# A change to a kernel

A Trainium2 kernel in raw Bass. Each change is traced through the code before it is run; then its result is given, and at the end why.

## The inputs

From the reference program:

~~~python
kernel_name = 'mk_seq_postln_d2_jaxref_r8_a2d4ea'
~~~

The reference program's inputs, by name, type and shape:

~~~text
L0_attn_x: float32 [8, 256, 256]
L0_attn_W_in: float32 [1024, 256]
L0_attn_conv_w: float32 [512, 1, 4]
L0_attn_conv_b: float32 [512]
L0_attn_W_out: float32 [256, 512]
L0_attn_W_mlp1: float32 [1024, 256]
L0_attn_W_mlp2: float32 [256, 1024]
L0_ffn_gate_w: float32 [32, 256]
L0_ffn_Wg: float32 [32, 256, 96]
L0_ffn_Wu: float32 [32, 256, 96]
L0_ffn_Wd: float32 [32, 96, 256]
L0_ffn_cWg: float32 [16, 256, 128]
L0_ffn_cWu: float32 [16, 256, 128]
L0_ffn_cWd: float32 [16, 128, 256]
L1_attn_Wq: float32 [256, 2048]
L1_attn_bq: float32 [2048]
L1_attn_Wk: float32 [256, 512]
L1_attn_bk: float32 [512]
L1_attn_Wv: float32 [256, 512]
L1_attn_bv: float32 [512]
L1_attn_Wo: float32 [2048, 256]
L1_attn_bo: float32 [256]
L1_ffn_gate_weight: float32 [16, 256]
L1_ffn_gate_up_weights: float32 [16, 352, 256]
L1_ffn_down_weights: float32 [16, 256, 176]
L1_ffn_shared_gate_up: float32 [704, 256]
L1_ffn_shared_down: float32 [256, 352]
~~~

## The kernel

This version passes the check below. Parts that the changes do not touch are left out, as marked.

~~~python
from contextlib import ExitStack
import numpy as np
import concourse.bass as bass
from concourse import mybir
ALU = mybir.AluOpType
ACT = mybir.ActivationFunctionType
AX_X = mybir.AxisListType.X
F32 = mybir.dt.float32
F32R = mybir.dt.float32r
BF16 = mybir.dt.bfloat16
U32 = mybir.dt.uint32
P = 128
D = 256
DC = D // P
N_TOK = 8 * 256
SEQ = 256
BLK = 512
N_BLK = N_TOK // BLK
BPH = 2
N_HALF = N_BLK // BPH
TT = BLK // P
D_IN = 512
CT = D_IN // P
TAPS = 4
D_MLP = 4 * D
MT = D_MLP // P
E0, I0, C0, IC0 = 32, 96, 16, 128
E1, I1, IS1 = 16, 176, 352
TILES_L = E0 * I0 // P
TILES_S = C0 * IC0 // P
H1 = E1 * I1 + IS1
TILES_1 = -(-H1 // P)
TILES_0 = TILES_L + TILES_S
NE = 32
SMALL = 0.05
HEADS, DH, KV = 16, 128, 4
GRP = HEADS // KV
SCALE = float(1.0 / np.sqrt(np.float32(DH)))
EPS = 1e-5
TINY = 1e-24 / D
def build_program(nc, xT, w_mix, conv_wb, gw0, gw1, moe_w, sel, w_att, att_b, ident_d, outT):
    with ExitStack() as keep:
        stack = [keep]
        def sb(name, shape, dt=F32):
            return stack[-1].enter_context(nc.sbuf_tensor(name, shape, dt))
        def sem(name):
            return keep.enter_context(nc.semaphore(name))
        xh = sb("xh", [P, DC, N_TOK], F32R)
        xl = sb("xl", [P, DC, N_TOK], F32R)
        ident = sb("ident", [P, P])
        ident_r = sb("ident_r", [P, P], F32R)
        ident_b = sb("ident_b", [P, P], BF16)
        mean_w = sb("mean_w", [P, P])
        eps_c = sb("eps_c", [P, 1])
        iota_f = sb("iota_f", [P, NE])
        ln_r = [sb(f"ln_r{i}", [P, DC, BLK]) for i in range(2)]
        ln_sq = sb("ln_sq", [P, DC, BLK])
        ln_sum = sb("ln_sum", [P, BLK])
        ln_std = sb("ln_std", [P, BLK])
        convw = sb("convw", [P, CT, TAPS + 1])
        attb = sb("attb", [P, HEADS + KV + KV + DC])
# ... lines 62 to 64 left out
        raw = [sb(f"raw{i}", [P, 1024]) for i in range(2)]
        with ExitStack() as phase:
            stack.append(phase)
            W_MIX = DC * 2 * D_IN + CT * D + DC * D_MLP + MT * D
            mixh = sb("mixh", [P, W_MIX], F32R)
            mixl = sb("mixl", [P, W_MIX], F32R)
# ... lines 71 to 85 left out
            NR = 3
# ... lines 87 to 89 left out
        W_ATT = DC * HEADS * DH + 2 * DC * KV * DH + HEADS * D
        atth = sb("atth", [P, W_ATT], F32R)
        attl = sb("attl", [P, W_ATT], F32R)
        with ExitStack() as phase:
            stack.append(phase)
            WT = 3 * D
# ... lines 96 to 104 left out
            HT = BPH * TT
# ... lines 106 to 138 left out
        ps = keep.enter_context(nc.psum_tensor("ps", [P, 8, BLK], F32))
        STAT = 7
        def f32(ap):
            return ap.bitcast(F32)
        def cols(b):
            return bass.ds(b * BLK, BLK)
        const_in = sem("const_in")
        const_ready = sem("const_ready")
        raw_in = [sem("raw_in0"), sem("raw_in1")]
        raw_hi = sem("raw_hi")
        raw_lo = sem("raw_lo")
# ... lines 150 to 190 left out
        g_dif = sem("g_dif")
        g_exp = sem("g_exp")
        g_part = sem("g_part")
        g_tr = sem("g_tr")
        g_cwt = sem("g_cwt")
        w_in = [sem("w_in0"), sem("w_in1")]
        w_hi = sem("w_hi")
        w_lo = sem("w_lo")
        seed_mm = sem("seed_mm")
        e_g = sem("e_g")
        e_u = sem("e_u")
        e_c = sem("e_c")
        e_dn = sem("e_dn")
# ... lines 204 to 229 left out
        o_lo = sem("o_lo")
        y_mm = sem("y_mm")
        store = sem("store")
        RAWW = 1024
        N_RAW_A = W_MIX // RAWW
        N_RAW_C = W_ATT // RAWW
        raw_dst = [(mixh, mixl, c * RAWW) for c in range(N_RAW_A)] + [(atth, attl, c * RAWW) for c in range(N_RAW_C)]
        def raw_load(sp, c):
            if c >= 2:
                sp.wait_ge(raw_lo, c - 1)
            src = w_mix[:, c * RAWW:(c + 1) * RAWW] if c < N_RAW_A else w_att[:, (c - N_RAW_A) * RAWW:(c - N_RAW_A + 1) * RAWW]
            sp.dma_start(raw[c % 2][:], src).then_inc(raw_in[c % 2], 16)
        def raw_split_hi(eng, copy, c):
            eng.wait_ge(raw_in[c % 2], 16 * (c // 2 + 1))
            h, _, o = raw_dst[c]
            copy(h[:, o:o + RAWW], raw[c % 2][:]).then_inc(raw_hi, 1)
        def raw_split_lo(eng, sub, c):
            eng.wait_ge(raw_hi, c + 1)
            h, l, o = raw_dst[c]
            sub(l[:, o:o + RAWW], raw[c % 2][:], f32(h[:, o:o + RAWW])).then_inc(raw_lo, 1)
        o_in, o_out, o_m1 = 0, DC * 2 * D_IN, DC * 2 * D_IN + CT * D
        o_m2 = o_m1 + DC * D_MLP
        def w_in_t(w, c, ot):
            return w[:, o_in + c * 2 * D_IN + ot * P:o_in + c * 2 * D_IN + (ot + 1) * P]
        def w_out_t(w, c, m):
            return w[:, o_out + c * D + m * P:o_out + c * D + (m + 1) * P]
        def w_m1_t(w, c, j):
            return w[:, o_m1 + c * D_MLP + j * P:o_m1 + c * D_MLP + (j + 1) * P]
        def w_m2_t(w, c, m):
            return w[:, o_m2 + c * D + m * P:o_m2 + c * D + (m + 1) * P]
# ... lines 260 to 262 left out
        def w_q_t(w, c, h):
            return w[:, o_q + c * HEADS * DH + h * DH:o_q + c * HEADS * DH + (h + 1) * DH]
        def w_k_t(w, c, k):
            return w[:, o_k + c * KV * DH + k * DH:o_k + c * KV * DH + (k + 1) * DH]
        def w_v_t(w, c):
            return w[:, o_v + c * KV * DH:o_v + (c + 1) * KV * DH]
        def w_o_t(w, h, m):
            return w[:, o_o + h * D + m * P:o_o + h * D + (m + 1) * P]
        def product(out, terms, first=True, last=True):
            n = 0
            for (ah_, al_), (bh_, bl_) in terms:
                for a, b in ((ah_, bh_), (ah_, bl_), (al_, bh_)):
                    mm = nc.tensor.matmul(out, a, b, start=first and n == 0, stop=last and n == 3 * len(terms) - 1,
                                          skip_group_check=True)
                    n += 1
            return mm
        block = keep.enter_context(nc.Block())
        @block.sync
        def _(sp):
# ... lines 282 to 291 left out
                raw_load(sp, c)
            with sp.Fori(1, N_BLK) as b:
                sp.wait_ge(r_h[0], b)
                sp.dma_start(a_x[:], xT[:, :, cols(b)]).then_inc(ax_in, 16)
                sp.wait_ge(n_r, b)
                sp.dma_start(a_xr[:], xT[:, :, cols(b)]).then_inc(axr_in, 16)
            def tile_loads(g, t, s):
                sp.dma_start(wraw[s][:], moe_w[t]).then_inc(w_in[s], 16)
                sp.dma_start(selt[s][:], sel[t]).then_inc(w_in[s], 16)
            sp.wait_ge(n_xl, N_BLK)
            for half in range(N_HALF):
                if half == 0:
                    for s in range(2):
                        tile_loads(s, s, s)
                else:
                    for s in range(2):
                        g = half * TILES_0 + s
                        sp.wait_ge(e_c, BPH * (g - 1))
                        tile_loads(g, s, s)
                with sp.Fori(1, TILES_0 // 2) as i:
                    for s in range(2):
                        g = half * TILES_0 + 2 * i + s
                        t = sp.snap(2 * i + s)
                        sp.wait_ge(e_c, BPH * (g - 1))
                        tile_loads(g, t, s)
                if half == 0:
                    for c in range(N_RAW_A, N_RAW_A + N_RAW_C):
                        raw_load(sp, c)
            sp.wait_ge(n_xl, 2 * N_BLK)
            with sp.Fori(0, N_BLK) as b:
                sp.wait_ge(n_xl, b + 2 * N_BLK)
                sp.dma_start(f32(xbh[:]), f32(xh[:, :, cols(b)])).then_inc(xb_in, 16)
                sp.dma_start(f32(xbl[:]), f32(xl[:, :, cols(b)])).then_inc(xb_in, 16)
            sp.wait_ge(n_xl, 3 * N_BLK)
            base = N_HALF * TILES_0
            for half in range(N_HALF):
                n_pairs = TILES_1 // 2
                for s in range(2):
                    g = base + half * TILES_1 + s
                    if half:
                        sp.wait_ge(e_c, BPH * (g - 1))
                    tile_loads(g, TILES_0 + s, (half * TILES_1 + s) % 2)
                with sp.Fori(1, n_pairs) as i:
                    for s in range(2):
                        g = base + half * TILES_1 + 2 * i + s
                        t = sp.snap(TILES_0 + 2 * i + s)
                        sp.wait_ge(e_c, BPH * (g - 1))
                        tile_loads(g, t, (half * TILES_1 + s) % 2)
                g = base + half * TILES_1 + TILES_1 - 1
                sp.wait_ge(e_c, BPH * (g - 1))
                tile_loads(g, TILES_0 + TILES_1 - 1, (half * TILES_1 + TILES_1 - 1) % 2)
            for b in range(N_BLK):
                sp.wait_ge(n_xn, 3 * N_BLK + b + 1)
                sp.dma_start(outT[:, :, b * BLK:(b + 1) * BLK], ln_r[b % 2][:]).then_inc(store, 16)
            sp.wait_ge(store, 16 * N_BLK)
        @block.gpsimd
        def _(pool):
            def rms_sum(i, b):
                pool.wait_ge(r_sq[i], b + 1)
                nc.gpsimd.tensor_tensor(rsum[i][:], rsq[i][:, 0], rsq[i][:, 1], ALU.add).then_inc(r_sum[i], 1)
            def ln_pool(k, r, later=True):
                if later:
                    pool.wait_ge(n_stat, 2 * k)
                pool.wait_ge(n_r, k + 1)
                nc.gpsimd.tensor_tensor(ln_sum[:], ln_r[r][:, 0], ln_r[r][:, 1], ALU.add).then_inc(n_sum, 1)
                pool.wait_ge(n_sq, k + 1)
                nc.gpsimd.tensor_tensor(ln_sum[:], ln_sq[:, 0], ln_sq[:, 1], ALU.add).then_inc(n_sum, 1)
            with pool.Fori(0, N_BLK) as b:
                rms_sum(0, b)
                for ct in range(CT):
                    pool.wait_ge(y_hi, b * CT + ct + 1)
                    nc.gpsimd.tensor_tensor(yl[:, ct], yt[:], f32(yh[:, ct]), ALU.subtract).then_inc(y_lo, 1)
                pool.wait_ge(axr_in, b * 16 + 16)
                pool.wait_ge(x1_done, b + 1)
                nc.gpsimd.tensor_tensor(a_xr[:], a_xr[:], a_x1[:], ALU.add).then_inc(x01_done, 1)
                rms_sum(1, b)
                ln_pool(b, 0, later=False)
            def tile_lo(g, s):
                pool.wait_ge(w_hi, g + 1)
                nc.gpsimd.tensor_tensor(wl[s][:], wraw[s][:], f32(wh[s][:]), ALU.subtract).then_inc(w_lo, 1)
            def raw_all(cs):
                for c in cs:
                    raw_split_hi(pool, nc.gpsimd.tensor_copy, c)
                    raw_split_lo(pool, lambda o, a, b_: nc.gpsimd.tensor_tensor(o, a, b_, ALU.subtract), c)
            for half in range(N_HALF):
                with pool.Fori(0, TILES_0 // 2) as i:
                    for s in range(2):
                        tile_lo(half * TILES_0 + 2 * i + s, s)
                for q in range(BPH):
                    ln_pool(N_BLK + half * BPH + q, q)
                if half == 0:
                    raw_all(range(N_RAW_A, N_RAW_A + N_RAW_C))
            with pool.Fori(0, N_BLK) as b:
                ln_pool(2 * N_BLK + b, 0)
            base = N_HALF * TILES_0
            for half in range(N_HALF):
                with pool.Fori(0, TILES_1 // 2) as i:
                    for s in range(2):
                        tile_lo(base + half * TILES_1 + 2 * i + s, (half * TILES_1 + s) % 2)
                tile_lo(base + half * TILES_1 + TILES_1 - 1, (half * TILES_1 + TILES_1 - 1) % 2)
                for q in range(BPH):
                    ln_pool(3 * N_BLK + half * BPH + q, q)
        @block.scalar
        def _(act):
            act.wait_ge(const_in, 5 * 16)
            nc.scalar.copy(gwh[:], gwr[:]).then_inc(const_ready, 1)
            nc.scalar.copy(ident_r[:], ident[:]).then_inc(const_ready, 1)
            nc.scalar.copy(ident_b[:], ident[:]).then_inc(const_ready, 1)
            for c in range(N_RAW_A):
                raw_split_hi(act, nc.scalar.copy, c)
            def rms_act(i, b, x):
                nc.scalar.activation(rsq[i][:], x[:], ACT.Square).then_inc(r_sq[i], 1)
                act.wait_ge(r_floor[i], b + 1)
                nc.scalar.activation(rrt[i][:], rrt[i][:], ACT.Sqrt).then_inc(r_root[i], 1)
                act.wait_ge(r_h[i], b + 1)
                nc.scalar.copy(hh[i][:], rsq[i][:]).then_inc(r_hh[i], 1)
            def ln_act(k, r, b, to_x=True):
                act.wait_ge(n_xc, k + 1)
                nc.scalar.activation(ln_sq[:], ln_r[r][:], ACT.Square).then_inc(n_sq, 1)
                act.wait_ge(n_stat, 2 * k + 2)
                nc.scalar.activation(ln_std[:], ps[:, STAT], ACT.Sqrt, bias=eps_c[:]).then_inc(n_std, 1)
                if to_x:
                    act.wait_ge(n_xn, k + 1)
                    nc.scalar.copy(xh[:, :, cols(b)], ln_r[r][:]).then_inc(n_xh, 1)
            with act.Fori(0, N_BLK) as b:
                act.wait_ge(ax_in, b * 16 + 16)
                rms_act(0, b, a_x)
                def xz_ev(ct):
                    act.wait_ge(xp_mm, b * CT + ct + 1)
                    nc.scalar.copy(xp[ct % 2][:, :, TAPS - 1:], ps[:, 4 + ct % 2].rearrange("p (a t) -> p a t", a=2)).then_inc(xp_ev, 1)
                    act.wait_ge(z_mm, b * CT + ct + 1)
                    nc.scalar.activation(sz[ct % 2][:], ps[:, 6], ACT.Silu).then_inc(z_ev, 1)
                def xc_act(ct):
                    act.wait_ge(conv_tap, (b * CT + ct + 1) * TAPS)
                    nc.scalar.activation(sxc[:], cacc[ct % 2][:].rearrange("p a t -> p (a t)"), ACT.Silu).then_inc(xc_silu, 1)
                def y_act(ct):
                    act.wait_ge(y_prod, b * CT + ct + 1)
                    nc.scalar.copy(yh[:, ct], yt[:]).then_inc(y_hi, 1)
                for ct in range(CT + 1):
                    if ct < CT:
# ... lines 432 to 442 left out
                ln_act(b, 0, b)
            def routing_act(u, layer):
                act.wait_ge(g_dif, u + 1)
                nc.scalar.activation(ex[:], ex[:], ACT.Exp).then_inc(g_exp, 1)
                if layer == 0:
                    nc.scalar.activation(sc[:], lg[:], ACT.Exp, scale=-1.0).then_inc(g_exp, 1)
            def tile_hi(g, s):
                act.wait_ge(w_in[s], 32 * (slot_uses(g, s) + 1))
                act.wait_ge(e_dn, BPH * (g - 1)) if not isinstance(g, int) or g >= 2 else None
                nc.scalar.copy(wh[s][:], wraw[s][:]).then_inc(w_hi, 1)
            def step_silu(n, q):
                act.wait_ge(e_g, n + 1)
                nc.scalar.activation(sg[q][:], ps[:, 4], ACT.Silu).then_inc(e_sg, 1)
            def step_hi(n, q):
                act.wait_ge(e_t2, n + 1)
                nc.scalar.copy(ah[q][:], t2[q][:]).then_inc(e_ah, 1)
            def tile_act(g, s):
                tile_hi(g, s)
                for q in range(BPH):
                    step_silu(BPH * g + q, q)
                    step_hi(BPH * g + q, q)
            def half_end_act(k0, done, b0, bias=None, to_x=True):
                act.wait_ge(e_dn, done)
                for q in range(BPH):
                    nc.scalar.copy(ln_r[q][:], ps[:, 2 * q:2 * q + 2]).then_inc(n_r, 1)
                for q in range(BPH):
                    ln_act(k0 + q, q, b0 + q, to_x)
            for half in range(N_HALF):
                routing_act(half, 0)
                for s in range(2):
                    tile_act(half * TILES_0 + s, s)
                with act.Fori(1, TILES_0 // 2) as i:
                    for s in range(2):
                        tile_act(half * TILES_0 + 2 * i + s, s)
                half_end_act(N_BLK + half * BPH, BPH * TILES_0 * (half + 1), half * BPH)
            def head_q(b, h):
                act.wait_ge(q_mm, b * HEADS + h + 1)
                nc.scalar.activation(qh[h % 2][:], ps[:, 6], ACT.Identity, bias=attb[:, h:h + 1]).then_inc(q_hi, 1)
            def head_soft(b, h):
                act.wait_ge(s_neg, b * HEADS + h + 1)
                for t in range(TT):
                    nc.scalar.activation(pr[h % 2][:, t], ps[:, 2 + t // 2, (t % 2) * SEQ:(t % 2 + 1) * SEQ], ACT.Exp,
                                         bias=smx[h % 2][:, t:t + 1], scale=SCALE,
                                         accum_out=ssum[h % 2][:, t:t + 1]).then_inc(s_exp, 1)
            def head_t(b, h):
                act.wait_ge(t_mm, b * HEADS + h + 1)
                nc.scalar.copy(pth[:], ps[:, 4:6].rearrange("p a (k q) -> p a k q", k=2)).then_inc(t_hi, 1)
            def head_o(b, h):
                act.wait_ge(o_mm, b * HEADS + h + 1)
                nc.scalar.activation(oh[:], ps[:, 7], ACT.Identity, bias=attb[:, HEADS + KV + h // GRP:HEADS + KV + h // GRP + 1]).then_inc(o_hi, 1)
            def kv_k(b, k):
                act.wait_ge(k_mm, b * KV + k + 1)
                nc.scalar.activation(kh[k % 2][:], ps[:, 6], ACT.Identity, bias=attb[:, HEADS + k:HEADS + k + 1]).then_inc(k_hi, 1)
            with act.Fori(0, N_BLK) as b:
                for t in range(TT):
                    act.wait_ge(v_mm, b * TT + t + 1)
                    nc.scalar.copy(vh[:, t], ps[:, 2 + t]).then_inc(v_hi, 1)
                att_schedule(b, k=kv_k, q=head_q, soft=head_soft, t=head_t, o=head_o)
                act.wait_ge(y_mm, b * HEADS + HEADS)
# ... lines 502 to 515 left out
                    act.wait_ge(store, 16 * BPH)
                half_end_act(3 * N_BLK + half * BPH, BPH * (base + TILES_1 * (half + 1)), half * BPH, to_x=False)
        @block.vector
        def _(dve):
            nc.vector.memset(mean_w[:], 1.0 / D).then_inc(const_ready, 1)
            nc.vector.memset(eps_c[:], EPS).then_inc(const_ready, 1)
            for i in range(2):
                nc.vector.memset(xp[i][:, :, 0:TAPS - 1], 0.0).then_inc(pad_zero, 1)
            dve.wait_ge(const_ready, 5)
            nc.vector.tensor_tensor(gwl[:], gwr[:], f32(gwh[:]), ALU.subtract).then_inc(const_ready, 1)
            for c in range(N_RAW_A):
                raw_split_lo(dve, lambda o, a, b_: nc.vector.tensor_tensor(o, a, b_, ALU.subtract), c)
            def rms_dve(i, b, x):
                dve.wait_ge(r_stat[i], b + 1)
                nc.vector.tensor_scalar(rrt[i][:], ps[:, STAT], TINY, None, ALU.max).then_inc(r_floor[i], 1)
                dve.wait_ge(r_root[i], b + 1)
                nc.vector.reciprocal(rrt[i][:], rrt[i][:]).then_inc(r_inv[i], 1)
                dve.wait_ge(r_inv[i], b + 1)
                nc.vector.tensor_tensor(rsq[i][:], x[:], rrt[i][:, None, :].broadcast_to([P, DC, BLK]), ALU.mult).then_inc(r_h[i], 1)
                dve.wait_ge(r_hh[i], b + 1)
                nc.vector.tensor_tensor(hl[i][:], rsq[i][:], f32(hh[i][:]), ALU.subtract).then_inc(r_hl[i], 1)
            def ln_dve(k, r, b, to_x=True):
                dve.wait_ge(n_stat, 2 * k + 1)
                nc.vector.tensor_tensor(ln_r[r][:], ln_r[r][:], ps[:, STAT:STAT + 1].broadcast_to([P, DC, BLK]), ALU.subtract).then_inc(n_xc, 1)
                dve.wait_ge(n_std, k + 1)
                nc.vector.reciprocal(ln_std[:], ln_std[:]).then_inc(n_inv, 1)
                dve.wait_ge(n_inv, k + 1)
                nc.vector.tensor_tensor(ln_r[r][:], ln_r[r][:], ln_std[:, None, :].broadcast_to([P, DC, BLK]), ALU.mult).then_inc(n_xn, 1)
                if to_x:
                    dve.wait_ge(n_xh, k + 1)
                    nc.vector.tensor_tensor(xl[:, :, cols(b)], ln_r[r][:], f32(xh[:, :, cols(b)]), ALU.subtract).then_inc(n_xl, 1)
            with dve.Fori(0, N_BLK) as b:
                rms_dve(0, b, a_x)
                def conv(ct):
# ... lines 550 to 552 left out
                    nc.vector.tensor_scalar(dst[:], src[:, :, TAPS - 1:], convw[:, ct, TAPS - 1:TAPS], convw[:, ct, TAPS:],
                                            ALU.mult, ALU.add).then_inc(conv_tap, 1)
                    for k in range(1, TAPS):
                        w = TAPS - 1 - k
                        dve.wait_ge(conv_tap, n + k)
                        nc.vector.scalar_tensor_tensor(out=dst[:], in0=src[:, :, w:w + SEQ], scalar=convw[:, ct, w:w + 1],
                                                       in1=dst[:], op0=ALU.mult, op1=ALU.add).then_inc(conv_tap, 1)
                def prod(ct):
                    dve.wait_ge(xc_silu, b * CT + ct + 1)
                    if ct >= 1:
                        dve.wait_ge(y_lo, b * CT + ct)
                    nc.vector.tensor_tensor(yt[:], sxc[:], sz[ct % 2][:], ALU.mult).then_inc(y_prod, 1)
                for ct in range(CT + 1):
                    if ct < CT:
# ... lines 567 to 573 left out
                for j in range(MT):
                    dve.wait_ge(m1_hi, b * MT + j + 1)
                    nc.vector.scalar_tensor_tensor(out=rl[:, j % NR], in0=ps[:, 4 + j % 3], scalar=0.0, in1=f32(rh[:, j % NR]),
                                                   op0=ALU.max, op1=ALU.subtract).then_inc(m1_lo, 1)
                dve.wait_ge(m2_mm, b * MT + MT)
                dve.wait_ge(x01_done, b + 1)
# ... lines 580 to 582 left out
            def link(ins):
                chain[0] += 1
                ins.then_inc(g_dve, 1)
                dve.wait_ge(g_dve, chain[0])
# ... lines 587 to 589 left out
            def bc(v):
                return v[:, :, None].broadcast_to([P, HT, NE])
# ... lines 592 to 638 left out
            def tile_dve(g, s):
                for q in range(BPH):
# ... lines 641 to 647 left out
                    dve.wait_ge(e_ah, n + 1)
                    nc.vector.tensor_tensor(al[q][:], t2[q][:], f32(ah[q][:]), ALU.subtract).then_inc(e_al, 1)
            for half in range(N_HALF):
                routing_dve(half, 0)
# ... lines 652 to 656 left out
            def head_q(b, h):
                dve.wait_ge(q_hi, b * HEADS + h + 1)
                nc.vector.scalar_tensor_tensor(out=ql[h % 2][:], in0=ps[:, 6], scalar=attb[:, h:h + 1], in1=f32(qh[h % 2][:]),
                                               op0=ALU.add, op1=ALU.subtract).then_inc(q_lo, 1)
            def head_soft(b, h):
                dve.wait_ge(s_mm, b * HEADS + h + 1)
                nc.vector.reduce_max(smx[h % 2][:], ps[:, 2:4].rearrange("p a (k q) -> p (a k) q", k=2), AX_X).then_inc(s_max, 1)
                dve.wait_ge(s_max, b * HEADS + h + 1)
                nc.vector.tensor_scalar(smx[h % 2][:], smx[h % 2][:], -SCALE, None, ALU.mult).then_inc(s_neg, 1)
                dve.wait_ge(s_exp, (b * HEADS + h + 1) * TT)
                nc.vector.reciprocal(ssum[h % 2][:], ssum[h % 2][:]).then_inc(s_inv, 1)
                dve.wait_ge(s_inv, b * HEADS + h + 1)
                nc.vector.tensor_tensor(pr[h % 2][:], pr[h % 2][:], ssum[h % 2][:, :, None].broadcast_to([P, TT, SEQ]), ALU.mult).then_inc(s_prob, 1)
            def head_t(b, h):
                dve.wait_ge(t_hi, b * HEADS + h + 1)
                nc.vector.tensor_tensor(ptl[:].rearrange("p a k q -> p a (k q)"), ps[:, 4:6], f32(pth[:]).rearrange("p a k q -> p a (k q)"), ALU.subtract).then_inc(t_lo, 1)
            def head_o(b, h):
                dve.wait_ge(o_hi, b * HEADS + h + 1)
                nc.vector.scalar_tensor_tensor(out=ol[:], in0=ps[:, 7], scalar=attb[:, HEADS + KV + h // GRP:HEADS + KV + h // GRP + 1], in1=f32(oh[:]),
                                               op0=ALU.add, op1=ALU.subtract).then_inc(o_lo, 1)
            def kv_k(b, k):
                dve.wait_ge(k_hi, b * KV + k + 1)
                nc.vector.scalar_tensor_tensor(out=kl[k % 2][:], in0=ps[:, 6], scalar=attb[:, HEADS + k:HEADS + k + 1], in1=f32(kh[k % 2][:]),
                                               op0=ALU.add, op1=ALU.subtract).then_inc(k_lo, 1)
            with dve.Fori(0, N_BLK) as b:
                for t in range(TT):
                    dve.wait_ge(v_hi, b * TT + t + 1)
                    nc.vector.tensor_tensor(vl[:, t], ps[:, 2 + t], f32(vh[:, t]), ALU.subtract).then_inc(v_lo, 1)
                att_schedule(b, k=kv_k, q=head_q, soft=head_soft, t=head_t, o=head_o)
                ln_dve(2 * N_BLK + b, 0, b)
# ... lines 687 to 693 left out
                        tile_dve(h0 + 2 * i + s, (par + s) % 2)
                tile_dve(h0 + TILES_1 - 1, 0)
                for q in range(BPH):
                    ln_dve(3 * N_BLK + half * BPH + q, q, 0, to_x=False)
        @block.tensor
        def _(pe):
            pe.wait_ge(const_ready, 6)
            def rms_pe(i, b):
                pe.wait_ge(r_sum[i], b + 1)
                nc.tensor.matmul(ps[:, STAT], mean_w[:], rsum[i][:], start=True, stop=True).then_inc(r_stat[i], 1)
            def ln_pe(k, later=True):
                if later:
                    pe.wait_ge(n_std, k)
                pe.wait_ge(n_sum, 2 * k + 1)
                nc.tensor.matmul(ps[:, STAT], mean_w[:], ln_sum[:], start=True, stop=True).then_inc(n_stat, 1)
                pe.wait_ge(n_sum, 2 * k + 2)
                nc.tensor.matmul(ps[:, STAT], mean_w[:], ln_sum[:], start=True, stop=True).then_inc(n_stat, 1)
            pe.wait_ge(raw_lo, N_RAW_A)
            with pe.Fori(0, N_BLK) as b:
                rms_pe(0, b)
                pe.wait_ge(r_hl[0], b + 1)
                act_h = [(hh[0][:, c], hl[0][:, c]) for c in range(DC)]
                for ct in range(CT):
                    if ct >= 2:
                        pe.wait_ge(xp_ev, b * CT + ct - 1)
                    product(ps[:, 4 + ct % 2], [((w_in_t(mixh, c, ct), w_in_t(mixl, c, ct)), act_h[c]) for c in range(DC)]).then_inc(xp_mm, 1)
                    if ct >= 1:
                        pe.wait_ge(z_ev, b * CT + ct)
                    product(ps[:, 6], [((w_in_t(mixh, c, CT + ct), w_in_t(mixl, c, CT + ct)), act_h[c]) for c in range(DC)]).then_inc(z_mm, 1)
                for ct in range(CT):
                    pe.wait_ge(y_lo, b * CT + ct + 1)
# ... lines 725 to 731 left out
                for j in range(MT + 2):
                    if j < MT:
                        if j >= 3:
                            pe.wait_ge(m1_lo, b * MT + j - 2)
                        product(ps[:, 4 + j % 3], [((w_m1_t(mixh, c, j), w_m1_t(mixl, c, j)), act_h[c]) for c in range(DC)]).then_inc(m1_mm, 1)
                    if j >= 2:
                        jj = j - 2
# ... lines 739 to 744 left out
            def routing_pe(u, half, layer):
                ne = E0 if layer == 0 else E1
                pe.wait_ge(n_xl, (1 if layer == 0 else 3) * N_BLK)
                pe.wait_ge(n_std, (1 if layer == 0 else 3) * N_BLK + half * BPH)
                for t in range(HT):
                    tok = slice(half * HT * P + t * P, half * HT * P + (t + 1) * P)
                    mm = product(ps[:, STAT, t * ne:(t + 1) * ne],
                                 [((xh[:, c, tok], xl[:, c, tok]), (gwh[:, layer, c, 0:ne], gwl[:, layer, c, 0:ne])) for c in range(DC)])
                mm.then_inc(g_mm, 1)
                for i in range(2 if layer == 0 else 1):
                    pe.wait_ge(g_part, tr_count(u, i) + 1)
                    for t in range(HT):
                        mm = nc.tensor.transpose(ps[0:3 * NE, STAT].bitcast(BF16)[:, t * P:(t + 1) * P],
                                                 cpart[i][:, t].rearrange("p a e -> p (a e)"), ident_b[:])
                    mm.then_inc(g_tr, 1)
            def seed(half):
                for q in range(BPH):
                    tok = slice((half * BPH + q) * BLK, (half * BPH + q + 1) * BLK)
                    for m in range(DC):
                        nc.tensor.matmul(ps[:, 2 * q + m], ident_r[:], xh[:, m, tok], start=True, stop=False, skip_group_check=True)
                        mm = nc.tensor.matmul(ps[:, 2 * q + m], ident_r[:], xl[:, m, tok], start=False, stop=False, skip_group_check=True)
                return mm
            def down(n, s, q):
                pe.wait_ge(e_al, n + 1)
                for m in range(DC):
                    o = 2 * D + m * P
                    mm = product(ps[:, 2 * q + m], [((wh[s][:, o:o + P], wl[s][:, o:o + P]), (ah[q][:], al[q][:]))], first=False, last=True)
                mm.then_inc(e_dn, 1)
            def tile_pe(g, s, half, table, first=False):
                pe.wait_ge(w_lo, g + 1)
                for q in range(BPH):
                    n = BPH * g + q
# ... lines 777 to 780 left out
                        product(ps[:, bank], [((wh[s][:, o + c * P:o + (c + 1) * P], wl[s][:, o + c * P:o + (c + 1) * P]),
                                               (xh[:, c, tok], xl[:, c, tok])) for c in range(DC)]).then_inc(done, 1)
                    if not (first and q == 0):
                        down(n - 1, s if q else 1 - s, 1 - q)
                    if not isinstance(n, int) or n >= 1:
                        pe.wait_ge(e_t2, n)
                    nc.tensor.matmul(ps[:, 6], selt[s][:], cwt[table][:, q * BLK:(q + 1) * BLK], start=True, stop=True).then_inc(e_c, 1)
            for half in range(N_HALF):
                routing_pe(half, half, 0)
                if half:
                    pe.wait_ge(n_r, N_BLK + half * BPH)
                seed(half)
                pe.wait_ge(g_cwt, 2 * (half + 1))
# ... lines 794 to 805 left out
            def kv_k(b, k):
                if k:
                    pass
                wait_q_bank(pe, b, k * GRP)
                product(ps[:, 6], [((w_k_t(atth, c, k), w_k_t(attl, c, k)), (xbh[:, c], xbl[:, c])) for c in range(DC)]).then_inc(k_mm, 1)
            def wait_q_bank(eng, b, h):
                if h:
                    eng.wait_ge(q_lo, b * HEADS + h)
            def head_q(b, h):
                if h % GRP == 0:
                    pe.wait_ge(k_lo, b * KV + h // GRP + 1)
                else:
                    wait_q_bank(pe, b, h)
                product(ps[:, 6], [((w_q_t(atth, c, h), w_q_t(attl, c, h)), (xbh[:, c], xbl[:, c])) for c in range(DC)]).then_inc(q_mm, 1)
            def head_s(b, h):
                pe.wait_ge(q_lo, b * HEADS + h + 1)
                if h:
                    pe.wait_ge(s_exp, (b * HEADS + h) * TT)
                k = (h // GRP) % 2
                for t in range(TT):
                    sq = slice((t // 2) * SEQ, (t // 2 + 1) * SEQ)
                    mm = product(ps[:, 2 + t // 2, (t % 2) * SEQ:(t % 2 + 1) * SEQ],
                                 [((qh[h % 2][:, t * P:(t + 1) * P], ql[h % 2][:, t * P:(t + 1) * P]), (kh[k][:, sq], kl[k][:, sq]))])
                mm.then_inc(s_mm, 1)
# ... lines 830 to 839 left out
            def head_o(b, h):
                pe.wait_ge(t_lo, b * HEADS + h + 1)
                if h:
                    pe.wait_ge(o_lo, b * HEADS + h)
                kc = slice((h // GRP) * DH, (h // GRP + 1) * DH)
                for a in range(2):
                    mm = product(ps[:, 7, a * SEQ:(a + 1) * SEQ],
                                 [((vh[:, 2 * a + kt, kc], vl[:, 2 * a + kt, kc]), (pth[:, a, kt], ptl[:, a, kt])) for kt in range(2)])
                mm.then_inc(o_mm, 1)
            def head_y(b, h):
                pe.wait_ge(o_lo, b * HEADS + h + 1)
                for m in range(DC):
                    mm = product(ps[:, m], [((w_o_t(atth, h, m), w_o_t(attl, h, m)), (oh[:], ol[:]))], first=False, last=h == HEADS - 1)
                mm.then_inc(y_mm, 1)
            pe.wait_ge(raw_lo, N_RAW_A + N_RAW_C)
            with pe.Fori(0, N_BLK) as b:
                pe.wait_ge(xb_in, b * 32 + 32)
                pe.wait_ge(n_r, b + 2 * N_BLK)
                for m in range(DC):
                    nc.tensor.matmul(ps[:, m], ident_r[:], xbh[:, m], start=True, stop=False, skip_group_check=True)
                    nc.tensor.matmul(ps[:, m], ident_r[:], xbl[:, m], start=False, stop=False, skip_group_check=True)
                for t in range(TT):
                    tok = slice(t * P, (t + 1) * P)
                    product(ps[:, 2 + t], [((xbh[:, c, tok], xbl[:, c, tok]), (w_v_t(atth, c), w_v_t(attl, c))) for c in range(DC)]).then_inc(v_mm, 1)
                pe.wait_ge(v_lo, b * TT + TT)
                att_schedule(b, k=kv_k, q=head_q, s=head_s, t=head_t, o=head_o, y=head_y)
# ... lines 866 to 878 left out
                        tile_pe(g0 + 2 * i + s, (par + s) % 2, half, 0)
                last = (par + TILES_1 - 1) % 2
                tile_pe(g0 + TILES_1 - 1, last, half, 0)
                down(BPH * (g0 + TILES_1) - 1, last, 1)
                for q in range(BPH):
                    ln_pe(3 * N_BLK + half * BPH + q)
def slot_uses(g, s):
    if isinstance(g, int):
        return g // 2
    return (g - s) // 2
def tr_count(u, i):
    return 2 * u + i if u < N_HALF else 2 * N_HALF + (u - N_HALF)
def att_schedule(b, k=None, q=None, s=None, soft=None, t=None, o=None, y=None):
    for h in range(-3, HEADS + 1):
        if t and 0 <= h < HEADS:
            t(b, h)
        if h + 3 < HEADS:
            if k and (h + 3) % GRP == 0:
                k(b, (h + 3) // GRP)
            if q:
                q(b, h + 3)
        if y and 1 <= h <= HEADS:
            y(b, h - 1)
        if o and 0 <= h < HEADS:
            o(b, h)
        if 0 <= h + 2 < HEADS:
            if s:
                s(b, h + 2)
            if soft:
                soft(b, h + 2)
def _rows(w, k):
    n = w.shape[1]
    return w.reshape(k, P, n).transpose(1, 0, 2).reshape(P, k * n)
# ... lines 912 to 917 left out
        full = full.reshape(n_tiles, P, D)
        if which < 2:
            full = full.reshape(n_tiles, P, DC, P).transpose(0, 3, 2, 1).reshape(n_tiles, P, D)
        out[:, :, which] = full
    return out.reshape(n_tiles, P, 3 * D)
def _selectors():
    import ml_dtypes
    s = np.zeros((TILES_0 + TILES_1, 3, NE, P), ml_dtypes.bfloat16)
    for t in range(TILES_L):
        for r in range(P):
            s[t, :, (t * P + r) // I0, r] = 1
    for t in range(TILES_S):
        s[TILES_L + t, :, 2 * t:2 * t + 2, :] = 1
    for t in range(TILES_1):
        for r in range(P):
            row = t * P + r
            if row < H1:
                s[TILES_0 + t, :, min(row // I1, E1), r] = 1
    return s.reshape(TILES_0 + TILES_1, 3 * NE, P)
def kernel(**inputs):
    import concourse.bacc as bacc
    from concourse.bass_utils import run_bass_kernel_spmd
    a = {k: np.ascontiguousarray(v) for k, v in inputs.items()}
    x = a["L0_attn_x"].reshape(N_TOK, D)
    arrays = {
        "x_t": x.T.reshape(DC, P, N_TOK).transpose(1, 0, 2),
        "w_mix": np.concatenate([
            _rows(a["L0_attn_W_in"].T, DC), _rows(a["L0_attn_W_out"].T, CT),
            _rows(a["L0_attn_W_mlp1"].T, DC), _rows(a["L0_attn_W_mlp2"].T, MT)], axis=1),
        "conv_wb": np.concatenate([
            a["L0_attn_conv_w"].reshape(CT, P, TAPS), a["L0_attn_conv_b"].reshape(CT, P, 1)], axis=2).transpose(1, 0, 2),
    }
    gates = []
    for w in (a["L0_ffn_gate_w"], a["L1_ffn_gate_weight"]):
        g = np.zeros((NE, D), w.dtype)
        g[:w.shape[0]] = w
        gates.append(_rows(g.T, DC).reshape(P, DC, NE))
    arrays["gw0"], arrays["gw1"] = gates
    def hidden_first(w):
        return w.transpose(0, 2, 1).reshape(-1, D)
    gu, dn = a["L1_ffn_gate_up_weights"], a["L1_ffn_down_weights"]
    sgu, sdn = a["L1_ffn_shared_gate_up"], a["L1_ffn_shared_down"]
    arrays["moe_w"] = np.concatenate([
        _tiles(hidden_first(a["L0_ffn_Wg"]), hidden_first(a["L0_ffn_Wu"]), a["L0_ffn_Wd"].reshape(-1, D), TILES_L),
        _tiles(hidden_first(a["L0_ffn_cWg"]), hidden_first(a["L0_ffn_cWu"]), a["L0_ffn_cWd"].reshape(-1, D), TILES_S),
        _tiles(np.concatenate([gu[:, :I1].reshape(-1, D), sgu[:IS1]]),
               np.concatenate([gu[:, I1:].reshape(-1, D), sgu[IS1:]]),
               np.concatenate([hidden_first(dn), sdn.T]), TILES_1)])
    arrays["sel"] = _selectors()
    arrays["w_att"] = np.concatenate([
        _rows(a["L1_attn_Wq"], DC), _rows(a["L1_attn_Wk"], DC), _rows(a["L1_attn_Wv"], DC), _rows(a["L1_attn_Wo"], HEADS)], axis=1)
    arrays["att_b"] = np.concatenate([
        a["L1_attn_bq"].reshape(HEADS, P), a["L1_attn_bk"].reshape(KV, P), a["L1_attn_bv"].reshape(KV, P),
        a["L1_attn_bo"].reshape(DC, P)]).T
    arrays["ident"] = np.eye(P, dtype=np.float32)
    arrays = {k: np.ascontiguousarray(v) for k, v in arrays.items()}
    nc = bacc.Bacc("TRN2", target_bir_lowering=False, num_devices=1)
    ins = [nc.dram_tensor(f"in_{k}", v.shape, mybir.dt.from_np(v.dtype), kind="ExternalInput").ap() for k, v in arrays.items()]
    out = nc.dram_tensor("out_t", (P, DC, N_TOK), F32, kind="ExternalOutput").ap()
    by = dict(zip(arrays, ins))
    build_program(nc, by["x_t"], by["w_mix"], by["conv_wb"], by["gw0"], by["gw1"], by["moe_w"], by["sel"],
                  by["w_att"], by["att_b"], by["ident"], out)
    r = run_bass_kernel_spmd(nc, [{f"in_{k}": v for k, v in arrays.items()}], core_ids=[0])
    got = r.results[0]["out_t"]
    return np.ascontiguousarray(got.transpose(1, 0, 2).reshape(D, N_TOK).T).reshape(8, SEQ, D)
~~~

## The check

Each version is built for the chip and then run in the instruction-level simulator with its race detector on. The run must end, and the outputs must be finite and agree with the reference within bounds. A version can fail by a data race, a semaphore race, a deadlock, NaN or inf, wrong values, a read of memory that it has not written, or a refusal by the build. The simulator fills memory that was never written with NaN and refuses most reads of bytes that still belong to an earlier tile. The race detector takes semaphore waits and drains, with what follows from them, as order. Queue order serves between TensorE's matmuls and transposes, except in the row-tile case below; on another engine it does not order a compute instruction's write after an earlier compute instruction's read, whatever the distance. It also counts as data races, when nothing orders them, two engines on one PSUM bank and 32-partition quadrant, reads included; two matmuls from different row tiles of one tiling mode into one bank and quadrant; and two Pool instructions in which different Q7 cores both read or both write the same 16 partitions, the cores being counted from each operand's start partition. A wait on an engine's compute instruction covers its earlier compute instructions. Most reads of SBUF or PSUM bytes last written under another tensor's name are refused, padding included.

## Change 1, to the kernel above

~~~diff
--- before.py
+++ after.py
@@ -9,6 +9,7 @@
 F32R = mybir.dt.float32r
 BF16 = mybir.dt.bfloat16
 U32 = mybir.dt.uint32
+U16 = mybir.dt.uint16
 P = 128
 D = 256
 DC = D // P
@@ -194,6 +195,10 @@
         g_tr = sem("g_tr")
         g_cwt = sem("g_cwt")
         w_in = [sem("w_in0"), sem("w_in1")]
+        sel_in = [sem("sel_in0"), sem("sel_in1")]
+        att_in = [sem("att_in0"), sem("att_in1")]
+        att_hi = sem("att_hi")
+        att_lo = sem("att_lo")
         w_hi = sem("w_hi")
         w_lo = sem("w_lo")
         seed_mm = sem("seed_mm")
@@ -233,20 +238,17 @@
         RAWW = 1024
         N_RAW_A = W_MIX // RAWW
         N_RAW_C = W_ATT // RAWW
-        raw_dst = [(mixh, mixl, c * RAWW) for c in range(N_RAW_A)] + [(atth, attl, c * RAWW) for c in range(N_RAW_C)]
         def raw_load(sp, c):
             if c >= 2:
                 sp.wait_ge(raw_lo, c - 1)
-            src = w_mix[:, c * RAWW:(c + 1) * RAWW] if c < N_RAW_A else w_att[:, (c - N_RAW_A) * RAWW:(c - N_RAW_A + 1) * RAWW]
-            sp.dma_start(raw[c % 2][:], src).then_inc(raw_in[c % 2], 16)
+            sp.dma_start(raw[c % 2][:], w_mix[:, c * RAWW:(c + 1) * RAWW]).then_inc(raw_in[c % 2], 16)
         def raw_split_hi(eng, copy, c):
             eng.wait_ge(raw_in[c % 2], 16 * (c // 2 + 1))
-            h, _, o = raw_dst[c]
-            copy(h[:, o:o + RAWW], raw[c % 2][:]).then_inc(raw_hi, 1)
+            copy(mixh[:, c * RAWW:(c + 1) * RAWW], raw[c % 2][:]).then_inc(raw_hi, 1)
         def raw_split_lo(eng, sub, c):
             eng.wait_ge(raw_hi, c + 1)
-            h, l, o = raw_dst[c]
-            sub(l[:, o:o + RAWW], raw[c % 2][:], f32(h[:, o:o + RAWW])).then_inc(raw_lo, 1)
+            o = c * RAWW
+            sub(mixl[:, o:o + RAWW], raw[c % 2][:], f32(mixh[:, o:o + RAWW])).then_inc(raw_lo, 1)
         o_in, o_out, o_m1 = 0, DC * 2 * D_IN, DC * 2 * D_IN + CT * D
         o_m2 = o_m1 + DC * D_MLP
         def w_in_t(w, c, ot):
@@ -295,28 +297,36 @@
                 sp.dma_start(a_x[:], xT[:, :, cols(b)]).then_inc(ax_in, 16)
                 sp.wait_ge(n_r, b)
                 sp.dma_start(a_xr[:], xT[:, :, cols(b)]).then_inc(axr_in, 16)
-            def tile_loads(g, t, s):
+            def att_load(c, r):
+                if not isinstance(c, int):
+                    sp.wait_ge(att_lo, c - 1)
+                sp.dma_start(raw[r][:], w_att[:, bass.ds(c * RAWW, RAWW)]).then_inc(att_in[r], 16)
+            def tile_loads(g, t, s, first=False):
+                if not first:
+                    sp.wait_ge(w_lo, g - 1)
                 sp.dma_start(wraw[s][:], moe_w[t]).then_inc(w_in[s], 16)
-                sp.dma_start(selt[s][:], sel[t]).then_inc(w_in[s], 16)
+                if not first:
+                    sp.wait_ge(e_c, BPH * (g - 1))
+                sp.dma_start(selt[s][:].bitcast(U16), sel[t]).then_inc(sel_in[s], 16)
             sp.wait_ge(n_xl, N_BLK)
             for half in range(N_HALF):
+                for s in range(2):
+                    tile_loads(half * TILES_0 + s, s, s, first=half == 0)
                 if half == 0:
-                    for s in range(2):
-                        tile_loads(s, s, s)
+                    for r in range(2):
+                        att_load(r, r)
+                def pairs(first, end, chunks):
+                    with sp.Fori(first, end) as i:
+                        for s in range(2):
+                            tile_loads(half * TILES_0 + 2 * i + s, sp.snap(2 * i + s), s)
+                        if chunks:
+                            for r in range(2):
+                                att_load(2 * i + r, r)
+                if half == 0:
+                    pairs(1, N_RAW_C // 2, True)
+                    pairs(N_RAW_C // 2, TILES_0 // 2, False)
                 else:
-                    for s in range(2):
-                        g = half * TILES_0 + s
-                        sp.wait_ge(e_c, BPH * (g - 1))
-                        tile_loads(g, s, s)
-                with sp.Fori(1, TILES_0 // 2) as i:
-                    for s in range(2):
-                        g = half * TILES_0 + 2 * i + s
-                        t = sp.snap(2 * i + s)
-                        sp.wait_ge(e_c, BPH * (g - 1))
-                        tile_loads(g, t, s)
-                if half == 0:
-                    for c in range(N_RAW_A, N_RAW_A + N_RAW_C):
-                        raw_load(sp, c)
+                    pairs(1, TILES_0 // 2, False)
             sp.wait_ge(n_xl, 2 * N_BLK)
             with sp.Fori(0, N_BLK) as b:
                 sp.wait_ge(n_xl, b + 2 * N_BLK)
@@ -325,21 +335,13 @@
             sp.wait_ge(n_xl, 3 * N_BLK)
             base = N_HALF * TILES_0
             for half in range(N_HALF):
-                n_pairs = TILES_1 // 2
+                g0, par = base + half * TILES_1, half * TILES_1
                 for s in range(2):
-                    g = base + half * TILES_1 + s
-                    if half:
-                        sp.wait_ge(e_c, BPH * (g - 1))
-                    tile_loads(g, TILES_0 + s, (half * TILES_1 + s) % 2)
-                with sp.Fori(1, n_pairs) as i:
+                    tile_loads(g0 + s, TILES_0 + s, (par + s) % 2, first=half == 0)
+                with sp.Fori(1, TILES_1 // 2) as i:
                     for s in range(2):
-                        g = base + half * TILES_1 + 2 * i + s
-                        t = sp.snap(TILES_0 + 2 * i + s)
-                        sp.wait_ge(e_c, BPH * (g - 1))
-                        tile_loads(g, t, (half * TILES_1 + s) % 2)
-                g = base + half * TILES_1 + TILES_1 - 1
-                sp.wait_ge(e_c, BPH * (g - 1))
-                tile_loads(g, TILES_0 + TILES_1 - 1, (half * TILES_1 + TILES_1 - 1) % 2)
+                        tile_loads(g0 + 2 * i + s, sp.snap(TILES_0 + 2 * i + s), (par + s) % 2)
+                tile_loads(g0 + TILES_1 - 1, TILES_0 + TILES_1 - 1, (par + TILES_1 - 1) % 2)
             for b in range(N_BLK):
                 sp.wait_ge(n_xn, 3 * N_BLK + b + 1)
                 sp.dma_start(outT[:, :, b * BLK:(b + 1) * BLK], ln_r[b % 2][:]).then_inc(store, 16)
@@ -366,29 +368,52 @@
                 nc.gpsimd.tensor_tensor(a_xr[:], a_xr[:], a_x1[:], ALU.add).then_inc(x01_done, 1)
                 rms_sum(1, b)
                 ln_pool(b, 0, later=False)
-            def tile_lo(g, s):
+            def pool_round(out, x):
+                return nc.gpsimd.tensor_tensor(out, x, x, ALU.max)
+            def tile_split(g, s, first=False):
+                pool.wait_ge(w_in[s], 8 * (g - s) + 16)
+                if not first:
+                    pool.wait_ge(e_dn, BPH * (g - 1))
+                pool_round(wh[s][:], wraw[s][:]).then_inc(w_hi, 1)
                 pool.wait_ge(w_hi, g + 1)
                 nc.gpsimd.tensor_tensor(wl[s][:], wraw[s][:], f32(wh[s][:]), ALU.subtract).then_inc(w_lo, 1)
-            def raw_all(cs):
-                for c in cs:
-                    raw_split_hi(pool, nc.gpsimd.tensor_copy, c)
-                    raw_split_lo(pool, lambda o, a, b_: nc.gpsimd.tensor_tensor(o, a, b_, ALU.subtract), c)
+            def att_split(c, r):
+                pool.wait_ge(att_in[r], 8 * (c - r) + 16)
+                cols_ = bass.ds(c * RAWW, RAWW)
+                pool_round(atth[:, cols_], raw[r][:]).then_inc(att_hi, 1)
+                pool.wait_ge(att_hi, c + 1)
+                nc.gpsimd.tensor_tensor(attl[:, cols_], raw[r][:], f32(atth[:, cols_]), ALU.subtract).then_inc(att_lo, 1)
             for half in range(N_HALF):
-                with pool.Fori(0, TILES_0 // 2) as i:
-                    for s in range(2):
-                        tile_lo(half * TILES_0 + 2 * i + s, s)
+                for s in range(2):
+                    tile_split(half * TILES_0 + s, s, first=half == 0)
+                if half == 0:
+                    for r in range(2):
+                        att_split(r, r)
+                def pairs(first, end, chunks):
+                    with pool.Fori(first, end) as i:
+                        for s in range(2):
+                            tile_split(half * TILES_0 + 2 * i + s, s)
+                        if chunks:
+                            for r in range(2):
+                                att_split(2 * i + r, r)
+                if half == 0:
+                    pairs(1, N_RAW_C // 2, True)
+                    pairs(N_RAW_C // 2, TILES_0 // 2, False)
+                else:
+                    pairs(1, TILES_0 // 2, False)
                 for q in range(BPH):
                     ln_pool(N_BLK + half * BPH + q, q)
-                if half == 0:
-                    raw_all(range(N_RAW_A, N_RAW_A + N_RAW_C))
             with pool.Fori(0, N_BLK) as b:
                 ln_pool(2 * N_BLK + b, 0)
             base = N_HALF * TILES_0
             for half in range(N_HALF):
-                with pool.Fori(0, TILES_1 // 2) as i:
+                g0, par = base + half * TILES_1, half * TILES_1
+                for s in range(2):
+                    tile_split(g0 + s, (par + s) % 2)
+                with pool.Fori(1, TILES_1 // 2) as i:
                     for s in range(2):
-                        tile_lo(base + half * TILES_1 + 2 * i + s, (half * TILES_1 + s) % 2)
-                tile_lo(base + half * TILES_1 + TILES_1 - 1, (half * TILES_1 + TILES_1 - 1) % 2)
+                        tile_split(g0 + 2 * i + s, (par + s) % 2)
+                tile_split(g0 + TILES_1 - 1, (par + TILES_1 - 1) % 2)
                 for q in range(BPH):
                     ln_pool(3 * N_BLK + half * BPH + q, q)
         @block.scalar
@@ -446,10 +471,6 @@
                 nc.scalar.activation(ex[:], ex[:], ACT.Exp).then_inc(g_exp, 1)
                 if layer == 0:
                     nc.scalar.activation(sc[:], lg[:], ACT.Exp, scale=-1.0).then_inc(g_exp, 1)
-            def tile_hi(g, s):
-                act.wait_ge(w_in[s], 32 * (slot_uses(g, s) + 1))
-                act.wait_ge(e_dn, BPH * (g - 1)) if not isinstance(g, int) or g >= 2 else None
-                nc.scalar.copy(wh[s][:], wraw[s][:]).then_inc(w_hi, 1)
             def step_silu(n, q):
                 act.wait_ge(e_g, n + 1)
                 nc.scalar.activation(sg[q][:], ps[:, 4], ACT.Silu).then_inc(e_sg, 1)
@@ -457,7 +478,6 @@
                 act.wait_ge(e_t2, n + 1)
                 nc.scalar.copy(ah[q][:], t2[q][:]).then_inc(e_ah, 1)
             def tile_act(g, s):
-                tile_hi(g, s)
                 for q in range(BPH):
                     step_silu(BPH * g + q, q)
                     step_hi(BPH * g + q, q)
@@ -469,9 +489,7 @@
                     ln_act(k0 + q, q, b0 + q, to_x)
             for half in range(N_HALF):
                 routing_act(half, 0)
-                for s in range(2):
-                    tile_act(half * TILES_0 + s, s)
-                with act.Fori(1, TILES_0 // 2) as i:
+                with act.Fori(0, TILES_0 // 2) as i:
                     for s in range(2):
                         tile_act(half * TILES_0 + 2 * i + s, s)
                 half_end_act(N_BLK + half * BPH, BPH * TILES_0 * (half + 1), half * BPH)
@@ -784,6 +802,8 @@
                         down(n - 1, s if q else 1 - s, 1 - q)
                     if not isinstance(n, int) or n >= 1:
                         pe.wait_ge(e_t2, n)
+                    if q == 0:
+                        pe.wait_ge(sel_in[s], 8 * (g - s) + 16)
                     nc.tensor.matmul(ps[:, 6], selt[s][:], cwt[table][:, q * BLK:(q + 1) * BLK], start=True, stop=True).then_inc(e_c, 1)
             for half in range(N_HALF):
                 routing_pe(half, half, 0)
@@ -851,7 +871,7 @@
                 for m in range(DC):
                     mm = product(ps[:, m], [((w_o_t(atth, h, m), w_o_t(attl, h, m)), (oh[:], ol[:]))], first=False, last=h == HEADS - 1)
                 mm.then_inc(y_mm, 1)
-            pe.wait_ge(raw_lo, N_RAW_A + N_RAW_C)
+            pe.wait_ge(att_lo, N_RAW_C)
             with pe.Fori(0, N_BLK) as b:
                 pe.wait_ge(xb_in, b * 32 + 32)
                 pe.wait_ge(n_r, b + 2 * N_BLK)
@@ -882,10 +902,6 @@
                 down(BPH * (g0 + TILES_1) - 1, last, 1)
                 for q in range(BPH):
                     ln_pe(3 * N_BLK + half * BPH + q)
-def slot_uses(g, s):
-    if isinstance(g, int):
-        return g // 2
-    return (g - s) // 2
 def tr_count(u, i):
     return 2 * u + i if u < N_HALF else 2 * N_HALF + (u - N_HALF)
 def att_schedule(b, k=None, q=None, s=None, soft=None, t=None, o=None, y=None):
@@ -921,18 +937,18 @@
         out[:, :, which] = full
     return out.reshape(n_tiles, P, 3 * D)
 def _selectors():
-    import ml_dtypes
-    s = np.zeros((TILES_0 + TILES_1, 3, NE, P), ml_dtypes.bfloat16)
+    one = 0x3F80
+    s = np.zeros((TILES_0 + TILES_1, 3, NE, P), np.uint16)
     for t in range(TILES_L):
         for r in range(P):
-            s[t, :, (t * P + r) // I0, r] = 1
+            s[t, :, (t * P + r) // I0, r] = one
     for t in range(TILES_S):
-        s[TILES_L + t, :, 2 * t:2 * t + 2, :] = 1
+        s[TILES_L + t, :, 2 * t:2 * t + 2, :] = one
     for t in range(TILES_1):
         for r in range(P):
             row = t * P + r
             if row < H1:
-                s[TILES_0 + t, :, min(row // I1, E1), r] = 1
+                s[TILES_0 + t, :, min(row // I1, E1), r] = one
     return s.reshape(TILES_0 + TILES_1, 3 * NE, P)
 def kernel(**inputs):
     import concourse.bacc as bacc
~~~

### Trace

1. The hunks in order.
 - `U16` is added; six new semaphores `sel_in[2]`, `att_in[2]`, `att_hi`, `att_lo`.
 - `raw_load` and `raw_split_*` now serve only the `mixh`/`mixl` chunks.
 - SP: `att_load` fills `raw[r]` among the tile loads; `tile_loads` takes its own waits on `w_lo` and `e_c`, and `selt` signals `sel_in`.
 - SP, layer 1: the loads are rewritten with the same indices.
 - Pool: `tile_split` writes `wh` and `wl`; `att_split` writes `atth` and `attl`.
 - ACT: `tile_hi` is removed; the first pair is folded into the loop.
 - PE: a `sel_in` wait before the selector matmul; `att_lo` replaces `raw_lo` before attention.
 - `slot_uses` is removed; selectors become uint16 with 0x3F80.

2. Constants: TILES_0 = 24 + 16 = 40; H1 = 2816 + 352 = 3168, so TILES_1 = 25. W_MIX = 2048 + 1024 + 2048 + 2048 = 7168, so N_RAW_A = 7. W_ATT = 4096 + 2048 + 4096 = 10240, so N_RAW_C = 10. The SP and Pool loops `pairs(1, N_RAW_C // 2, True)` run i = 1..4 and take chunks 2..9; chunks 0 and 1 come before. All ten chunks are split, matching `pe.wait_ge(att_lo, N_RAW_C)`.

3. Do the new count formulas match? `w_in[s]` now rises by 16 per tile. `8 * (g - s) + 16` gives 16 at g=0, 32 at g=2, and 336 = 16·21 at g=40, the 21st use of slot 0. Layer 1 half 1 starts at g0 = 80 + 25 = 105, slot (25+0)%2 = 1: 8·104 + 16 = 848 = 16·53, and slot 1 has had 52 uses (1..103). The last, g=129, slot (25+24)%2 = 1: 1040 = 16·65. `sel_in` is the same. `att_in[r]` at c=8 is 80, the fifth use. All agree.

4. Can two DMAs in flight share one semaphore? The Trainium skill's DMA page warns of that. `w_in[s]` for g is issued after `sp.wait_ge(w_lo, g - 1)`, so tile g-2 was split, which followed Pool's wait on its load. `sel_in[s]` for g follows `e_c >= 2(g-1)`, after PE waited for the sel of g-2. `att_in[r]` for c follows `att_lo >= c - 1`. Each wait has one set of increments behind it.

5. Buffer reuse. `wraw[s]`: `w_lo >= g-1` covers both Pool reads of tile g-2. `selt[s]`: tile g-2's two matmuls precede `e_c` 2(g-1). `wh`/`wl`: `e_dn >= 2(g-1)` counts downs 0..2g-3, the last of which is the last read of tile g-2; gate and up reads are earlier on PE. At g=41 the wait is 80, which needs the half's closing down; that call lies among omitted lines for layer 0, and the same count was required by the removed `tile_hi` at g=41 and by `half_end_act`.
 Pool reads back `wh` after `pool.wait_ge(w_hi, g + 1)`, so same-engine order is not relied on; `att_hi` does the same.

6. Does the unguarded `att_load(0, 0)` and `(1, 1)` overwrite mix data? SP has passed `n_xl >= 4`. That increment is DVE's, after all DVE splits, and DVE waited for ACT's copies through `raw_hi`. Closed.

7. `atth` may lie on bytes of the closed `mixh` phase, and it is now written sooner. Pool's write follows `att_in`, whose DMA follows `n_xl >= 4`. Before that, DVE waited `m2_mm` at MT of block 3, covering PE's last mix reads, and ACT and Pool work through `n_xh` and `n_stat`. The same chain covers first uses of `wh`, `wl` and `selt`. In layer 1, `first=half == 0` drops waits at g = 80 and 81, but SP has passed `n_xl >= 12`, far after tiles 78 and 79.

8. Removed ACT waits: what hung on them? `tile_hi` gave ACT `w_in` and `e_dn >= 2(g-1)`. `ah[q]` at step n was last read by down(n-2), which PE issues in step n-1 before the gate product of n; `step_silu` waits `e_g >= n+1`, so that is covered. DVE's `al` read of step n-2 precedes `e_t2` of n, waited in `step_hi`. `sg[q]` at n was read by DVE at n-2, presumably before `e_t2`, waited in ACT's earlier step; the reading line is in the omitted tile_dve.

9. The reverse effect: `w_lo` used to imply ACT had finished step 2g-1, so PE's writes of bank 4 could have leaned on it. The waits before the gate and up products are in the omitted part of tile_pe. At q=1 the old `w_lo` could give no such cover for step 2g, so an explicit wait must already exist for that step there; whether it is equally worded for q=0 is not shown. The selector bank 6 has its printed `pe.wait_ge(e_t2, n)`. No fault follows from printed lines.

10. Deadlock? Take i=1 in half 0. SP: wraw 2 after `w_lo >= 1`, sel 2 after `e_c >= 2`, wraw 3 after `w_lo >= 2`, sel 3 after `e_c >= 4`, then chunk 2 after `att_lo >= 1`. Pool: tiles 0, 1, chunks 0, 1, tile 2 needing `e_dn >= 2`. That value comes in PE tile 1 at q=0, needing `w_lo >= 2` and sel of tile 0 for the matmuls before it; both are already issued. Tile 1's own sel is issued before chunks 0 and 1.
 Middle, i=4: chunk 8 needs `att_lo >= 7`, that is chunk 6, which Pool splits after tile 7; tile 7 needs `e_dn >= 12`, met in PE tile 6, whose sel SP issued a trip earlier. No cycle.
 Half turn: tile 41's sel needs `e_c >= 80`, all of half 0, and the half's ending uses no later load. Pool runs `ln_pool` before tile 40, and its inputs do not wait on tile 40. In layer 1 the last load needs `e_c >= 256`, tiles to 127, before SP reaches the stores; ACT's printed store wait comes before the last half's ending only, so the tiles do not need it.

11. Legality. `nc.gpsimd.tensor_tensor(out, x, x, ALU.max)` is SBUF only, equal start partitions; max(x, x) is x, and the F32R output is rounded as the passing subtracts into F32R are. The removed path rounded attention weights with a Pool copy, and the later subtract uses whatever high part was written, so the split stays consistent. The `selt` view is uint16, as `sel` now is, so no DMA cast arises on SP, which the Trainium skill's DMA page reserves to GpSimd. 0x3F80 is bf16 1.0; PE reads the same tensor name as BF16.
 Runtime slices `bass.ds(c * RAWW, RAWW)` reach at most 9·1024 + 1024 = 10240, inside the row.

12. Names: `raw_dst`, `slot_uses`, `tile_hi` have no remaining printed user. Six semaphores more is small beside the 256 on the core, of which some are reserved. No SBUF tensor grows.

13. Weighing. No printed line yields a race, cycle or wrong count. The riskiest new access is Pool's early write of `atth`, closed by `pool.wait_ge(att_in[r], 8 * (c - r) + 16)` behind SP's `n_xl` wait. The residue is the omitted bank waits of tile_pe. The forecast is that the version passes.

Verdict before the run: it passes the check (chance of passing: 82 in 100).

### Result

The version was refused by the build.

~~~text
AssertionError: tensor_tensor on nc.gpsimd: max with in0 dt.float32, in1 dt.float32 and out dt.float32r has no Pool-engine datapath: with a floating-point out the Pool engine runs only pow, or add, subtract and mult on floating-point inputs (neuron-cc: NCC_IBIR766 "the Pool engine only supports pow/add/subtract/mult for float TensorTensor", or NCC_IXCG966 / NCC_IXCG083 when in0 is a 32- or 64-bit integer); use nc.vector.tensor_tensor
  line 349, in build_program: @block.gpsimd
  line 388, in _: tile_split(half * TILES_0 + s, s, first=half == 0)
  line 377, in tile_split: pool_round(wh[s][:], wraw[s][:]).then_inc(w_hi, 1)
  line 372, in pool_round: return nc.gpsimd.tensor_tensor(out, x, x, ALU.max)
~~~

## Trying a fix

The build refuses `tensor_tensor` on `nc.gpsimd` with `ALU.max`, float32 inputs and a float32r output: Pool has only pow, add, subtract and mult there. The call is `nc.gpsimd.tensor_tensor(out, x, x, ALU.max)` in `pool_round`, a helper that the change added. The first caller is `tile_split(0, 0, first=True)`, writing `wh[0]` from `wraw[0]`; `att_split` would meet the same refusal for `atth`. Step 11 judged max by its value and its operands' memory, not by the engine's operations. To keep the splits on Pool, a repair must supply a Pool operation that rounds float32 into float32r. The passing kernel already did so with `nc.gpsimd.tensor_copy` for the attention chunks. Mending the helper covers both callers and keeps the splits on Pool, which the message's suggested `nc.vector` would not. No other printed Pool instruction uses max.

~~~diff
--- before.py
+++ after.py
@@ -370,5 +370,5 @@
                 ln_pool(b, 0, later=False)
             def pool_round(out, x):
-                return nc.gpsimd.tensor_tensor(out, x, x, ALU.max)
+                return nc.gpsimd.tensor_copy(out, x)
             def tile_split(g, s, first=False):
                 pool.wait_ge(w_in[s], 8 * (g - s) + 16)
~~~

The passing kernel built the same Pool copy from float32 into float32r, so the refusal should go. Operands, semaphores and waits stay as they were, and the later subtract still takes the remainder of whatever high part the copy wrote. The risk is a second fault hidden behind the early refusal: a bank wait in the left-out part of `tile_pe` that leaned on ACT's removed copy, or the uint16 view of `selt`. The printed counts close, so a pass is likely. Chance of passing: 86 in 100.

The patched version passed the check.

The pass confirms that the Pool copy into float32r is accepted and that the rest of the change holds in the check; the left-out bank waits, which the forecast named as a risk, gave no fault. The patched version was not run on a chip. The patch cures the fault, adds no order and gives up no part of the change. The one helper serves both callers, so no other printed place needs mending.

## Why change 1 failed

The deciding rule comes from the message: Pool's `tensor_tensor` has a short list of operations for a floating-point output, and taking the larger of two inputs is not on it. Before the change the printed Pool `tensor_tensor` calls used add and subtract alone, and rounding into F32R was a copy: `nc.scalar.copy` for `wh`, a Pool copy for `atth`.

On a chip. The build refuses this version, so no program exists and nothing reaches a chip.

The trace in hindsight. Step 11 went wrong. It closed the call in `pool_round` as legal from its memory, its start partitions and the identity max(x, x) = x, with the rounding of the F32R output likened to "the passing subtracts". That likeness covers the output dtype, not the operation. In the printed lines of the passing kernel `ALU.max` appears on `nc.vector` alone, which marks the call as a new pairing of engine and operation. The printed code does not state the rule; the message does. Step 13 took over the error: it placed the remaining risk in the omitted bank waits and forecast a pass. Step 11 named the Pool copy of the removed path, which was the safe form for the new helper too.

The counts stand. In step 3, slot 0 takes g = 0, 2, ..., 40, so g=40 is the 21st use and 8·40 + 16 = 336 agrees; slot 1 before g=105 takes 1..103, which is 52 uses. Step 10's bound for the last load holds as well: g=129 gives 2·128 = 256.

To carry over. When a change gives a Pool `tensor_tensor` an ALU operation that no passing Pool call uses, check that operation against the engine's list for a floating-point output; by the message the engine then runs only pow, or add, subtract and mult on floating-point inputs.
